# Last layer's bias seeded into the `ps_z` accumulators by TensorE instead of a ScalarE fill

A Trainium2 kernel in raw Bass, reviewed for correctness before it was run.

## The reference

~~~python
import numpy as np
import jax
import jax.numpy as jnp
def _softmax(x, axis=-1):
    return jax.nn.softmax(x, axis=axis)
def _gelu(x):
    return jax.nn.gelu(x, approximate=True)
def _silu(x):
    return jax.nn.silu(x)
def _sigmoid(x):
    return jax.nn.sigmoid(x)
def _layernorm(x, axis=-1, eps=1e-05):
    m = jnp.mean(x, axis=axis, keepdims=True)
    v = jnp.var(x, axis=axis, keepdims=True)
    return (x - m) / jnp.sqrt(v + eps)
def _scatter_add(tgt, idx, src, axis=0):
    return tgt.at[idx].add(src)
def _segment_sum(src, seg, n):
    return jax.ops.segment_sum(src, seg, n)
kernel_name = 'mk_gnn_resnorm_d1_gnn_r64_e00aa3'
def setup_inputs(seed: int=0):
    np.random.seed(seed)
    _w = jnp.asarray
    def _rec_inputs():
        import jax
        import jax.numpy as jnp
        _gk = jax.random.key(seed)
        x = -6.415e-05 + 1 * jax.random.normal(jax.random.fold_in(_gk, 1), (20000, 512), jnp.float32)
        src = jax.random.randint(jax.random.fold_in(_gk, 2), (5000,), 0, 20000, jnp.int32)
        dst = jax.random.randint(jax.random.fold_in(_gk, 3), (5000,), 0, 20000, jnp.int32)
        _o = jnp.argsort(dst, stable=True)
        src = src[_o]
        dst = dst[_o]
        return (x, src, dst)
    x, src, dst = _rec_inputs()
    def _L0_gnn_setup():
        import jax, jax.numpy as jnp
        import numpy as np
        N_NODES = 20000
        N_EDGES = 5000
        D_IN = 512
        D_HID = 512
        EPS = 1e-05
        def _xavier(key, shape):
            fan_in, fan_out = (shape[1], shape[0])
            limit = np.sqrt(6.0 / (fan_in + fan_out)).astype(np.float32)
            return jax.random.uniform(key, shape, jnp.float32, -limit, limit)
        def _sage_conv(h, src, dst, Wl, bl, Wr):
            msg = h[src]
            s = jax.ops.segment_sum(msg, dst, num_segments=N_NODES)
            cnt = jax.ops.segment_sum(jnp.ones((src.shape[0], 1), h.dtype), dst, num_segments=N_NODES)
            agg = s / jnp.maximum(cnt, 1.0)
            return agg @ Wl.T + bl + h @ Wr.T
        def _layer_norm(h, g, b):
            mu = jnp.mean(h, axis=-1, keepdims=True)
            var = jnp.mean((h - mu) ** 2, axis=-1, keepdims=True)
            return (h - mu) * jax.lax.rsqrt(var + EPS) * g + b
        def _prelu(h, a):
            return jnp.where(h >= 0, h, a * h)
        key = jax.random.key(seed)
        ks = jax.random.split(key, 16)
        x = jax.random.normal(ks[0], (N_NODES, D_IN), jnp.float32)
        edge_index = jax.random.randint(ks[1], (2, N_EDGES), 0, N_NODES, jnp.int64)
        dims = [(D_IN, D_HID), (D_HID, D_HID), (D_HID, D_HID)]
        inp = {'x': x, 'edge_index': edge_index}
        for i, (din, dout) in enumerate(dims):
            inp[f'Wl{i}'] = _xavier(ks[2 + 3 * i], (dout, din))
            inp[f'bl{i}'] = jnp.zeros((dout,), jnp.float32)
            inp[f'Wr{i}'] = _xavier(ks[3 + 3 * i], (dout, din))
            inp[f'g{i}'] = jnp.ones((dout,), jnp.float32)
            inp[f'b{i}'] = jnp.zeros((dout,), jnp.float32)
        inp['a_prelu'] = jnp.full((1,), 0.25, jnp.float32)
        return inp
    _L0_gnn_all = _L0_gnn_setup()
    _L0_gnn_in = {k: v for k, v in _L0_gnn_all.items() if k in ('Wl0', 'bl0', 'Wr0', 'g0', 'b0', 'Wl1', 'bl1', 'Wr1', 'g1', 'b1', 'Wl2', 'bl2', 'Wr2', 'g2', 'b2', 'a_prelu')}
    del _L0_gnn_all
    return {'x': x, 'src': src, 'dst': dst, 'L0_gnn_Wl0': _L0_gnn_in['Wl0'], 'L0_gnn_bl0': _L0_gnn_in['bl0'], 'L0_gnn_Wr0': _L0_gnn_in['Wr0'], 'L0_gnn_g0': _L0_gnn_in['g0'], 'L0_gnn_b0': _L0_gnn_in['b0'], 'L0_gnn_Wl1': _L0_gnn_in['Wl1'], 'L0_gnn_bl1': _L0_gnn_in['bl1'], 'L0_gnn_Wr1': _L0_gnn_in['Wr1'], 'L0_gnn_g1': _L0_gnn_in['g1'], 'L0_gnn_b1': _L0_gnn_in['b1'], 'L0_gnn_Wl2': _L0_gnn_in['Wl2'], 'L0_gnn_bl2': _L0_gnn_in['bl2'], 'L0_gnn_Wr2': _L0_gnn_in['Wr2'], 'L0_gnn_g2': _L0_gnn_in['g2'], 'L0_gnn_b2': _L0_gnn_in['b2'], 'L0_gnn_a_prelu': _L0_gnn_in['a_prelu']}
def reference(x, src, dst, L0_gnn_Wl0, L0_gnn_bl0, L0_gnn_Wr0, L0_gnn_g0, L0_gnn_b0, L0_gnn_Wl1, L0_gnn_bl1, L0_gnn_Wr1, L0_gnn_g1, L0_gnn_b1, L0_gnn_Wl2, L0_gnn_bl2, L0_gnn_Wr2, L0_gnn_g2, L0_gnn_b2, L0_gnn_a_prelu):
    import jax
    import jax.numpy as jnp
    def _L0_gnn_ref(x, edge_index, Wl0, bl0, Wr0, g0, b0, Wl1, bl1, Wr1, g1, b1, Wl2, bl2, Wr2, g2, b2, a_prelu):
        import jax, jax.numpy as jnp
        import numpy as np
        N_NODES = 20000
        N_EDGES = 5000
        D_IN = 512
        D_HID = 512
        EPS = 1e-05
        def _xavier(key, shape):
            fan_in, fan_out = (shape[1], shape[0])
            limit = np.sqrt(6.0 / (fan_in + fan_out)).astype(np.float32)
            return jax.random.uniform(key, shape, jnp.float32, -limit, limit)
        def _sage_conv(h, src, dst, Wl, bl, Wr):
            msg = h[src]
            s = jax.ops.segment_sum(msg, dst, num_segments=N_NODES)
            cnt = jax.ops.segment_sum(jnp.ones((src.shape[0], 1), h.dtype), dst, num_segments=N_NODES)
            agg = s / jnp.maximum(cnt, 1.0)
            return agg @ Wl.T + bl + h @ Wr.T
        def _layer_norm(h, g, b):
            mu = jnp.mean(h, axis=-1, keepdims=True)
            var = jnp.mean((h - mu) ** 2, axis=-1, keepdims=True)
            return (h - mu) * jax.lax.rsqrt(var + EPS) * g + b
        def _prelu(h, a):
            return jnp.where(h >= 0, h, a * h)
        src, dst = (edge_index[0], edge_index[1])
        params = [(Wl0, bl0, Wr0, g0, b0), (Wl1, bl1, Wr1, g1, b1), (Wl2, bl2, Wr2, g2, b2)]
        h = x
        residual = 0.0
        for Wl, bl, Wr, g, b in params:
            h = residual + _sage_conv(h, src, dst, Wl, bl, Wr)
            h = _layer_norm(h, g, b)
            h = _prelu(h, a_prelu)
            residual = h
        return h
    edge_index = jnp.stack([src, dst])
    x = _layernorm(x + _L0_gnn_ref(x, edge_index, L0_gnn_Wl0, L0_gnn_bl0, L0_gnn_Wr0, L0_gnn_g0, L0_gnn_b0, L0_gnn_Wl1, L0_gnn_bl1, L0_gnn_Wr1, L0_gnn_g1, L0_gnn_b1, L0_gnn_Wl2, L0_gnn_bl2, L0_gnn_Wr2, L0_gnn_g2, L0_gnn_b2, L0_gnn_a_prelu), axis=-1)
    return x
_drawn_inputs = setup_inputs
def setup_inputs(seed=0):
    import zlib
    import numpy as np
    out = dict(_drawn_inputs(seed))
    spreads = {'L0_gnn_bl0': (0.0, 0.1),
     'L0_gnn_g0': (1.0, 0.2),
     'L0_gnn_b0': (0.0, 0.1),
     'L0_gnn_bl1': (0.0, 0.1),
     'L0_gnn_g1': (1.0, 0.2),
     'L0_gnn_b1': (0.0, 0.1),
     'L0_gnn_bl2': (0.0, 0.1),
     'L0_gnn_g2': (1.0, 0.2),
     'L0_gnn_b2': (0.0, 0.1)}
    factors = {}
    for name, (base, spread) in spreads.items():
        noise = np.random.default_rng([zlib.crc32(name.encode()), seed]).standard_normal(out[name].shape)
        drawn = base * np.exp(spread * noise) if base else spread * noise
        out[name] = jnp.asarray(drawn.astype(out[name].dtype))
    for name, factor in factors.items():
        out[name] = (out[name] * factor).astype(out[name].dtype)
    return out
~~~

## The kernel before

This version passed the check below.

Parts that the change does not touch are left out, as marked.

~~~python
from contextlib import ExitStack
import numpy as np
import concourse.bass as bass
from concourse import mybir
P = 128
ALU = mybir.AluOpType
ACT = mybir.ActivationFunctionType
F32 = mybir.dt.float32
F32R = mybir.dt.float32r
BF16 = mybir.dt.bfloat16
I32 = mybir.dt.int32
L = 3
EPS = 1e-5
FAR = 65536.0
APART = 1048576.0
EDGES = P - 1
def reach(eng, sem, count):
    if count > 0:
        eng.wait_ge(sem, count)
def build_program(nc, x, wT, bl, g, b, a_prelu, ident_in, const_in, edge_cols_in, edge_last_in, edge_rows_in,
                  edge_no_in, out):
    N, D = x.shape
    KC = D // P
    ET = edge_cols_in.shape[2]
    EP = ET * P
    NT = -(-(N + ET) // P)
    assert D == 512 and ET % 2 == 0 and NT > ET and N < 2 ** 15
    edge_units = [(t, t + 1) for t in range(0, ET, 2)]
    plain_units = [tuple(range(t, min(t + 2, NT))) for t in range(ET, NT, 2)]
    UL = len(edge_units) + len(plain_units)
    UNITS = L * UL
    LEAD = len(plain_units) - 2 * len(edge_units) + 1
    assert LEAD >= 20
    ORDER = plain_units[:LEAD]
    for i, tiles in enumerate(edge_units):
        ORDER += [tiles, *plain_units[LEAD + 2 * i:min(LEAD + 2 * i + 2, len(plain_units) - 1)]]
    ORDER += plain_units[-1:]
    assert len(ORDER) == UL
    AHEAD = [sum(len(t) for t in ORDER[:i]) for i in range(UL)]
    EDGE_AT = [l * UL + ORDER.index(tiles) for l in range(L) for tiles in edge_units]
    def here(no):
        l, pos = divmod(no, UL)
        return l == 0 or l == L - 1 and pos % 2 == 0
    class Unit:
        def __init__(self, no):
            self.no = no
            self.exists = 0 <= no < UNITS
            if not self.exists:
                return
            self.l, self.pos = divmod(no, UL)
            self.tiles = ORDER[self.pos]
            self.n = len(self.tiles)
            self.edge = self.tiles[0] < ET
            self.ahead = NT * self.l + AHEAD[self.pos]
            self.upto = self.ahead + self.n
            self.r2, self.r3 = no % 2, no % 3
            self.here = here(no)
            self.shifts = len([n for n in range(no + 1) if here(n) == self.here])
            self.eno = len(edge_units) * self.l + self.tiles[0] // 2
            self.ring, self.lap = self.pos % OB, self.pos // OB
            self.o_ahead, self.o_upto = self.ahead - NT * (L - 1), self.upto - NT * (L - 1)
    def uses(ring, n, below):
        return len(range(ring, below, n))
    h_dram = [nc.dram_tensor(f"h{l + 1}_scratch", [NT * P, D], F32).ap() for l in range(L - 1)]
    xp_dram = nc.dram_tensor("x_by_slot", [NT * P, D], F32).ap()
    node_dram = nc.dram_tensor("node_of_rank", [EP, 1], I32).ap()
    slot_dram = nc.dram_tensor("slot_of_node", [NT * P, 1], I32).ap()
    rowtab_dram = nc.dram_tensor("edge_row_table", [ET, 2 * P], F32).ap()
    with ExitStack() as ctx:
        def sb(name, shape, dt=F32, where=ctx):
            return where.enter_context(nc.sbuf_tensor(name, shape, dt))
        def sem(name):
            return ctx.enter_context(nc.semaphore(name))
        OB = 6
        wide = [P, KC, D]
        w_sb = [None] * (2 * L)
        for w in range(2, 2 * L):
            w_sb[w] = sb(f"w{w}", wide)
        stage = sb("stage", wide)
        w_neg = sb("w_neg", [P, KC])
        ident = sb("ident", [P, P])
        const = sb("const", [P, const_in.shape[1]])
        gain = sb("gain", [P, L, D])
        shift = sb("shift", [P, L, D])
        bias_rows = sb("bias_rows", [P, L, D])
        nought = sb("nought", [P, D], F32R)
        bias_neg = sb("bias_neg", [P, L])
        ones_full = sb("ones_full", [P, P], F32R)
        slope = sb("slope", [P, 1])
        sign = sb("sign", [P, 1])
        minus_half = sb("minus_half", [P, 4])
        eps = sb("eps", [P, 1])
        hin = [sb(f"hin{i}", [P, 2, D]) for i in range(3)]
        hT = [sb(f"hT{i}", [P, 2, KC, P]) for i in range(2)]
        y = [sb(f"y{i}", [P, 2, D]) for i in range(2)]
        hout = [sb(f"hout{i}", [P, 2, D]) for i in range(3)]
        junk = [sb(f"junk{i}", [P, D]) for i in range(2)]
        ssq = [sb(f"ssq{i}", [P, 4]) for i in range(2)]
        veps = [sb(f"veps{i}", [P, 4]) for i in range(2)]
        rstd = [sb(f"rstd{i}", [P, 4]) for i in range(2)]
        osum = [sb(f"osum{i}", [P, 2]) for i in range(OB)]
        oneg = [sb(f"oneg{i}", [P, 2]) for i in range(OB)]
        omove = [sb(f"omove{i}", [P, 2]) for i in range(OB)]
        msg = [sb(f"msg{i}", [P, D]) for i in range(2)]
        rowtab = sb("rowtab", [P, 2, 2, P])
        same = [sb(f"same{i}", [P, P]) for i in range(2)]
        over = [sb(f"over{i}", [P, P]) for i in range(2)]
        sumT = [sb(f"sumT{i}", [P, KC, P]) for i in range(2)]
        edge_cols = sb("edge_cols", [P, 3, ET], I32)
        node_get = sb("node_get", [P, NT], I32)
        node_put = sb("node_put", [P, NT], I32)
        src_slot = sb("src_slot", [P, ET], I32)
        slot_int = sb("slot_int", [P, ET], I32)
        rank_row = sb("rank_row", [P, ET], I32)
        node_found = sb("node_found", [P, ET], I32)
        dcol = sb("dcol", [P, ET])
        ncol = sb("ncol", [P, ET])
        dlast = sb("dlast", [P, ET])
        is_end = sb("is_end", [P, ET])
        apart = sb("apart", [P, ET])
        offs = sb("offs", [P, ET])
        rank = sb("rank", [P, ET])
        total = sb("total", [P, 1])
        fcol = sb("fcol", [P, ET])
        key = [sb(f"key{i}", [P, ET]) for i in range(2)]
        key_int = [sb(f"key_int{i}", [P, ET], I32) for i in range(2)]
        key_part = sb("key_part", [P, ET], I32)
        key_hi = [sb(f"key_hi{i}", [P, ET]) for i in range(2)]
        key_lo = [sb(f"key_lo{i}", [P, ET]) for i in range(2)]
        zeros = sb("zeros", [P, ET])
        HB = 3
        room = sumT[0][:].rearrange("p k n -> p (k n)").bitcast(BF16)
        HW = NT + 1 + P
# ... lines 134 to 147 left out
        TRI, TILE_ROW, PLACE_ROW = 0, P, P + NT + 1
        EDGE_NO, SLOT_NO, DEAD = 2 * P + NT + 1, 2 * P + NT + 1 + ET, 2 * P + 2 * NT + 1 + ET
# ... lines 150 to 158 left out
        ps_t = ctx.enter_context(nc.psum_tensor("ps_t", [P, 2, D], F32))
        ps_z = [ctx.enter_context(nc.psum_tensor(f"ps_z{i}", [P, 2, D], F32)) for i in range(2)]
        ps_s = [ctx.enter_context(nc.psum_tensor(f"ps_s{i}", [P, D], F32)) for i in range(2)]
# ... lines 162 to 165 left out
        W_SLOT = {1: 3, 2: 24, 3: 32, 4: 40, 5: 48}
        W_DIAG = (2, 4)
        BATCH = 8
        BATCHES = -(-ET // BATCH)
        KNOWN_SLOT = [EDGE_AT[BATCH // 2 * b] - 4 for b in range(BATCHES)]
        EARLY, HALF = 18, 11
        NODE_SLOT = [2 + t if t < EARLY else EDGE_AT[(t - EARLY) // 2] + 1 + t % 2 for t in range(ET)]
        PLACES = EDGE_AT[1:HALF] + [T + i for T in EDGE_AT[HALF:len(edge_units)] for i in range(3)] + [UL, UL + 1, UL + 2]
        PUT_SLOT = PLACES[:ET]
        COUNT_SLOT = 0
        COUNTS_A_SLOT = 3
        TABLE_SLOT = COUNT_SLOT + 1 + -(-ET // COUNTS_A_SLOT)
        SRC_AHEAD = 6
        assert all(NODE_SLOT[t] < KNOWN_SLOT[t // BATCH] < PUT_SLOT[t] for t in range(ET)) and TABLE_SLOT + 3 < LEAD - 1 and PUT_SLOT[0] > TABLE_SLOT + 4
        assert len(PUT_SLOT) == ET and PUT_SLOT[-1] + 2 < EDGE_AT[len(edge_units)] - SRC_AHEAD
        def stats(T):
            last, old = Unit(T - 1), Unit(T - 4)
            if old.exists and old.l < L - 1:
                old = Unit(-1)
            return last, old, slice(0 if last.exists else 2, 4 if old.exists else 2)
        ident_in_sem, const_in_sem = sem("ident_in_sem"), sem("const_in_sem")
        cols_in, rows_in, affine_in, bias_in = sem("cols_in"), sem("rows_in"), sem("affine_in"), sem("bias_in")
        stage_in, w_mean, w_moved, w_diag, w_signed = (
            sem("stage_in"), sem("w_mean"), sem("w_moved"), sem("w_diag"), sem("w_signed"))
        bias_mean, bias_moved, seeded, filled = sem("bias_mean"), sem("bias_moved"), sem("seeded"), sem("filled")
        ready, prep, small, row_step = sem("ready"), sem("prep"), sem("small"), sem("row_step")
        split_out, counted, count_read = sem("split_out"), sem("counted"), sem("count_read")
# ... lines 193 to 201 left out
        squared, veps_done, rstd_done = sem("squared"), sem("veps_done"), sem("rstd_done")
        gained, shifted, shifted_here, h_done, affine_signed = (
            sem("gained"), sem("shifted"), sem("shifted_here"), sem("h_done"), sem("affine_signed"))
        rt_in = sem("rt_in")
        m_in = [sem(f"m_in{j}") for j in range(2)]
# ... lines 207 to 213 left out
        def sync_program(sp):
# ... lines 215 to 269 left out
            for l in range(L):
                sp.dma_start(bias_rows[:, l, :], spread(bl[l], P)).then_inc(bias_in, 16)
            sp.dma_start(slope[:], spread(a_prelu, P)).then_inc(affine_in, 16)
            for l in range(L):
# ... lines 274 to 279 left out
            for T in range(-5, UNITS + 3):
                for stage_, ahead in ((store_x, 2), (load_h, 3), (load_residual, -1), (load_rowtab, 5), (store_h, -3)):
                    u = Unit(T + ahead)
                    if u.exists:
                        stage_(u)
# ... lines 285 to 293 left out
        def tensor_program(pe):
            def count_signs(i):
                pe.wait_ge(split_out, i + 1)
                begin, end = i % ET == 0, i % ET == ET - 1
                pe.matmul(signs_a, ones_short[:], tiles_above[i % HB], start=begin, stop=end)
                pe.matmul(signs_b, places_from[i % HB], tiles_above[i % HB], start=begin, stop=end).then_inc(counted, 1)
            def count_tile(i):
                pe.wait_ge(split_out, i + 1)
                above, from_ = tiles_above[i % HB], places_from[i % HB]
                begin, end = i == 0, i == ET - 1
                pe.matmul(count_a, ones_short[:], above[:, 0:NT], start=begin, stop=False)
                pe.matmul(count_a, from_, above[:, 1:NT + 1], start=False, stop=end)
                pe.matmul(count_b, from_, above[:, 0:NT], start=begin, stop=end).then_inc(counted, 1)
            def turn(u):
                if u.l == 0:
                    for j in range(u.n):
                        pe.wait_ge(x_in[u.r3][j], 16 * (u.no // 3 + 1))
                else:
                    pe.wait_ge(h_in[u.r3], 16 * (u.no // 3 + 1 - uses(u.r3, 3, UL)))
                reach(pe, taken, u.no)
                for j in range(u.n):
                    for k in range(KC):
                        mm = pe.transpose(ps_t[:, j, k * P:(k + 1) * P], hin[u.r3][:, j, k * P:(k + 1) * P], ident[:])
                mm.then_inc(turned, 1)
            def sum_messages(u, j):
                if not u.edge:
                    return
                if u.eno == 0:
                    pe.wait_ge(table_done, 3)
                pe.wait_ge(e_same, 2 * u.eno + j + 1)
                pe.wait_ge(m_in[j], 16 * (u.eno + 1))
                reach(pe, e_carry, 2 * u.eno + j - 1)
                for k in range(KC):
                    mm = pe.matmul(ps_s[j][:, k * P:(k + 1) * P], msg[j][:, k * P:(k + 1) * P], same[j][:],
                                   start=True, stop=True)
                mm.then_inc(e_summed, 1)
            def product(acc, a, w, stop):
                for k in range(KC):
                    mm = pe.matmul(acc, a[:, k, :], w_sb[w][:, k, :], start=False, skip_group_check=True,
                                   stop=stop and k == KC - 1)
                return mm
            def product_self(u, j):
                if j >= u.n:
                    return
                if j == 0:
                    pe.wait_ge(taken, u.no + 1)
                    if u.pos == 0:
                        pe.wait_ge(w_moved, KC * (2 * u.l + 1))
                pe.wait_ge(filled, u.ahead + j + 1)
                mm = product(ps_z[u.r2][:, j, :], hT[u.r2][:, j], 2 * u.l, not u.edge)
                if not u.edge:
                    mm.then_inc(z_ready, 1)
            def product_mean(u, j):
                if not u.edge:
                    return
                if u.tiles[0] == 0 and j == 0:
                    pe.wait_ge(w_moved, KC * (2 * u.l + 2))
                pe.wait_ge(e_carry, 2 * u.eno + j + 1)
                product(ps_z[u.r2][:, j, :], sumT[j], 2 * u.l + 1, True).then_inc(z_ready, 1)
            def turn_table(parts):
                for j, (t0, t1) in enumerate(parts):
                    mm = pe.transpose(ps_s[0][0:t1 - t0, j * P:(j + 1) * P], table[:, t0:t1], ident[:])
                mm.then_inc(table_turned, 1)
            pe.wait_ge(ready, 1)
            for acc in ps_z:
                for j in range(2):
                    mm = pe.matmul(acc[:, j, :], ones_full[:], nought[:], start=True, stop=True)
            mm.then_inc(seeded, 1)
            pe.wait_ge(const_in_sem, 16)
            pe.wait_ge(ident_in_sem, 16)
            pe.wait_ge(prep, 3)
            pe.matmul(ends_ahead, tri, is_end[:], start=True, stop=True)
            pe.matmul(ends_in_all, ones_full[:].bitcast(F32), is_end[:], start=True, stop=True).then_inc(small, 1)
            for i in range(ET):
                count_tile(i)
            pe.wait_ge(count_read, 1)
            turn_table([(0, ET)])
            pe.wait_ge(row_step, 4)
            pe.transpose(last_runs, run[:, P - 1:P], ident[0:ET, 0:ET]).then_inc(small, 1)
            pe.wait_ge(row_step, 5)
            pe.transpose(ahead_turned, runs_ahead[0:1, 0:ET], ident[0:1, 0:1]).then_inc(small, 1)
            for T in range(-1, UNITS):
                ahead, u = Unit(T + 1), Unit(T)
                if ahead.exists:
                    turn(ahead)
                for i in range(ET):
                    if T == COUNT_SLOT + 1 + i // COUNTS_A_SLOT:
                        if i == 0:
                            pe.wait_ge(table_done, 1)
                            pe.wait_ge(row_step, 6)
                        count_signs(ET + i)
                if ahead.exists:
                    sum_messages(ahead, 0)
                if u.exists:
# ... lines 388 to 391 left out
                    product_self(u, 1)
                    product_mean(u, 0)
                    product_mean(u, 1)
                if T == TABLE_SLOT + 1:
                    pe.wait_ge(count_read, 2)
                    turn_table([(0, P), (P, NT)])
        def scalar_program(act):
            def center(w, c):
                act.wait_ge(stage_in, 16 * (w + 1))
                if w > 0:
                    act.wait_ge(squared, Unit(W_SLOT[w] + c).ahead)
                reach(act, w_signed, w - 1)
                nc.scalar.activation(junk[0][:], stage[:, c, :], ACT.Identity, scale=-1.0 / D,
                                     accum_out=w_neg[:, c:c + 1]).then_inc(w_mean, 1)
                act.wait_ge(w_mean, KC * w + c + 1)
                nc.scalar.activation(w_sb[w][:, c, :], stage[:, c, :], ACT.Identity,
                                     bias=w_neg[:, c:c + 1]).then_inc(w_moved, 1)
            def center_bias(l):
                rows_, mean = bias_rows[:, l, :], bias_neg[:, l:l + 1]
                nc.scalar.activation(junk[0][:], rows_, ACT.Identity, scale=-1.0 / D, accum_out=mean).then_inc(bias_mean, 1)
                act.wait_ge(bias_mean, l + 1)
                nc.scalar.activation(rows_, rows_, ACT.Identity, bias=mean).then_inc(bias_moved, 1)
            def take(u):
                act.wait_ge(turned, u.no + 1)
                reach(act, z_ready, Unit(u.no - 2).upto if u.no >= 2 else 0)
                nc.scalar.copy(hT[u.r2][:, 0:u.n].rearrange("p j k n -> p (j k n)"),
                               ps_t[:, 0:u.n, :].rearrange("p j d -> p (j d)")).then_inc(taken, 1)
            def square(u, j):
                if j >= u.n:
                    return
                act.wait_ge(z_ready, u.ahead + j + 1)
                reach(act, veps_done, u.no - 1)
                reach(act, squared, Unit(u.no - 1).ahead + j + 1 if u.no > 0 else 0)
                nc.scalar.activation(junk[j][:], ps_z[u.r2][:, j, :], ACT.Square,
                                     accum_out=ssq[u.r2][:, j:j + 1]).then_inc(squared, 1)
            def variance(T):
                last, old, at = stats(T)
                if last.exists:
                    act.wait_ge(squared, last.upto)
                if old.exists:
                    act.wait_ge(o_squared, old.o_upto)
                reach(act, rstd_done, T - 2)
                nc.scalar.activation(veps[(T - 1) % 2][:, at], ssq[(T - 1) % 2][:, at], ACT.Identity, scale=1.0 / D,
                                     bias=eps[:, 0:1]).then_inc(veps_done, 1)
            def fill(u, j):
                if j >= u.n:
                    return
                if u.no >= 2:
                    before = Unit(u.no - 2)
                    act.wait_ge(gained, min(before.ahead + j + 1, before.upto))
                nc.scalar.copy(ps_z[u.r2][:, j, :], bias_rows[:, u.l, :]).then_inc(filled, 1)
            def sign_tile(t):
                i = ET + t
                act.wait_ge(counted, i - HB + 1)
                nc.scalar.activation(tiles_above[i % HB], tile_row, ACT.Sign, bias=key_hi[1][:, t:t + 1])
                nc.scalar.activation(places_from[i % HB], place_row, ACT.Sign,
                                     bias=key_lo[1][:, t:t + 1]).then_inc(split_out, 1)
            def out_square(u, j):
                if u.l < L - 1 or j >= u.n:
                    return
                act.wait_ge(o_mean, u.pos + 1)
                if u.pos == 0:
                    act.wait_ge(w_moved, 2 * L * KC)
                reach(act, veps_done, u.no + 2)
                nc.scalar.activation(stage[:, 2 * u.r2 + j, :], o_sb[u.ring][:, j, :], ACT.Square, bias=oneg[u.ring][:, j:j + 1],
                                     accum_out=ssq[(u.no + 3) % 2][:, 2 + j:3 + j]).then_inc(o_squared, 1)
            def out_norm(u, j):
                if u.l < L - 1 or j >= u.n:
                    return
                act.wait_ge(o_move, u.pos + 1)
                nc.scalar.activation(o_sb[u.ring][:, j, :], o_sb[u.ring][:, j, :], ACT.Identity,
                                     scale=rstd[(u.no + 3) % 2][:, 2 + j:3 + j], bias=omove[u.ring][:, j:j + 1]).then_inc(o_done, 1)
            for c in range(KC):
                center(0, c)
            act.wait_ge(bias_in, 16 * L)
            for l in range(L):
                center_bias(l)
            act.wait_ge(bias_moved, L)
            act.wait_ge(seeded, 1)
            for T in range(-1, UNITS + 4):
                last, ahead, u = Unit(T - 1), Unit(T + 1), Unit(T)
                if last.exists:
                    square(last, 1)
                if 0 < T < UNITS + 4:
                    variance(T)
                if ahead.exists:
                    take(ahead)
                old = Unit(T - 4)
                if old.exists:
                    out_norm(old, 0)
                    out_norm(old, 1)
                if ahead.exists:
                    fill(ahead, 0)
                old = Unit(T - 3)
                if old.exists:
                    out_square(old, 0)
# ... lines 488 to 500 left out
        def gpsimd_program(pool):
# ... lines 502 to 518 left out
            def find_source(u):
                if not u.edge or u.l != 1:
                    return
                if u.tiles[0] == 0:
# ... lines 523 to 526 left out
            def gather_messages(u):
# ... lines 528 to 535 left out
                for j, t in enumerate(u.tiles):
                    index = edge_cols[:, 2, t:t + 1] if u.l == 0 else src_slot[:, t:t + 1]
                    pool.indirect_dma_start(msg[j][:], None, x if u.l == 0 else h_dram[u.l - 1],
                                            bass.IndirectOffsetOnAxis(index, 0)).then_inc(m_in[j], 16)
            def root(T):
                last, old, at = stats(T)
                pool.wait_ge(veps_done, T)
                before, old_before, _ = stats(T - 2)
                if before.exists:
                    pool.wait_ge(gained, before.upto)
                if old_before.exists:
                    pool.wait_ge(o_done, old_before.o_upto)
# ... lines 548 to 553 left out
            def add_shift(u):
                if u.here:
                    return
                if u.shifts == 1:
                    pool.wait_ge(affine_signed, 1)
                pool.wait_ge(gained, u.upto)
                moved = shift[:, u.l:u.l + 1, :].to_broadcast([P, u.n, D])
                nc.gpsimd.tensor_tensor(y[u.r2][:, 0:u.n, :], y[u.r2][:, 0:u.n, :], moved, ALU.add).then_inc(shifted, 1)
            def put_out(u):
                if u.l < L - 1:
                    return
                for j, t in enumerate(u.tiles):
                    pool.wait_ge(o_done, u.o_ahead + j + 1)
                    pool.indirect_dma_start(out, bass.IndirectOffsetOnAxis(node_put[:, t:t + 1], 0),
                                            o_sb[u.ring][:, j, :], None,
                                            bounds_check=N - 1, oob_is_err=False).then_inc(o_put[u.ring][j], 16)
            pool.wait_ge(nodes_known, 1)
            pool.wait_ge(cols_in, 16)
            for T in range(-3, UNITS + 6):
                last = Unit(T - 1)
                if 0 < T < UNITS + 4:
                    root(T)
                old = Unit(T - 5)
                if old.exists:
                    put_out(old)
                for stage_, ahead in ((gather_x, 3), (gather_messages, 3), (find_source, SRC_AHEAD)):
                    u = Unit(T + ahead)
                    if u.exists:
                        stage_(u)
                for t in range(ET):
# ... lines 584 to 588 left out
                    if T == PUT_SLOT[t]:
# ... lines 590 to 593 left out
                        pool.indirect_dma_start(slot_dram, bass.IndirectOffsetOnAxis(node_put[:, t:t + 1], 0),
                                                slot_int[:, t:t + 1], None,
                                                bounds_check=N - 1, oob_is_err=False).then_inc(slots_put, 16)
                for w in W_DIAG:
                    if T == W_SLOT[w] - 2:
# ... lines 599 to 604 left out
        def vector_program(dve):
# ... lines 606 to 625 left out
            def find_edge_nodes(b):
                at = slice(BATCH * b, min(BATCH * (b + 1), ET))
                dve.wait_ge(nodes_found[b], 16 * len(range(ET)[at]))
                then(nc.vector.tensor_copy(offs[:, at], node_found[:, at]))
                then(nc.vector.tensor_tensor(fcol[:, at], dcol[:, at], offs[:, at], ALU.subtract))
                then(nc.vector.tensor_tensor(fcol[:, at], fcol[:, at], is_end[:, at], ALU.mult))
                then(nc.vector.tensor_tensor(offs[:, at], offs[:, at], fcol[:, at], ALU.add))
                then(nc.vector.tensor_scalar(node_get[:, at], offs[:, at], 0.0, float(N - 1), ALU.max, ALU.min))
                nc.vector.tensor_tensor(node_put[:, at], offs[:, at], dead_far[:, at], ALU.add).then_inc(nodes_known, 1)
            def normal(u):
# ... lines 636 to 640 left out
                for j in range(u.n):
                    nc.vector.scalar_tensor_tensor(y[u.r2][:, j, :], ps_z[u.r2][:, j, :], rstd[u.r2][:, j:j + 1],
                                                   gain[:, u.l, :], ALU.mult, ALU.mult).then_inc(gained, 1)
            def sign_affine():
                then(nc.vector.tensor_scalar(sign[:], slope[:], 1.0, -2.0, ALU.is_gt, ALU.mult))
# ... lines 646 to 653 left out
            def add_shift_here(u):
                if not u.here:
                    return
                dve.wait_ge(gained, u.upto)
                moved = shift[:, u.l:u.l + 1, :].to_broadcast([P, u.n, D])
                nc.vector.tensor_tensor(y[u.r2][:, 0:u.n, :], y[u.r2][:, 0:u.n, :], moved, ALU.add).then_inc(shifted_here, 1)
            def prelu(u):
                dve.wait_ge(shifted_here if u.here else shifted, u.shifts)
                if u.no - 3 < UL * (L - 1):
                    reach(dve, h_stored[u.r3], 16 * (u.no // 3))
                nc.vector.scalar_tensor_tensor(hout[u.r3][:, 0:u.n, :], y[u.r2][:, 0:u.n, :], slope[:, 0:1],
                                               y[u.r2][:, 0:u.n, :], ALU.mult, ALU.max).then_inc(h_done, 1)
            def compare(u):
                if not u.edge:
# ... lines 668 to 672 left out
                                                   ALU.is_equal, ALU.mult)
                    nc.vector.scalar_tensor_tensor(same[j][:], rowtab[:, j, 0, :], dcol[:, t:t + 1], rowtab[:, j, 1, :],
                                                   ALU.is_equal, ALU.mult).then_inc(e_same, 1)
            def carry(u, j):
                if not u.edge:
                    return
                dve.wait_ge(e_summed, 2 * u.eno + j + 1)
                if u.eno > 0:
                    before = Unit(EDGE_AT[u.eno - 1])
                    dve.wait_ge(z_ready, before.ahead + j + 1)
                if u.tiles[j] == 0:
                    nc.vector.tensor_copy(sumT[j][:].rearrange("p k n -> p (k n)"), ps_s[j][:]).then_inc(e_carry, 1)
                    return
                if u.eno == 0:
                    dve.wait_ge(slot_stored, 32)
                dve.wait_ge(e_carry, 2 * u.eno + j)
                dve.wait_ge(e_same, 2 * u.eno + 2)
                for k in range(KC):
                    ins = nc.vector.scalar_tensor_tensor(sumT[j][:, k, :], over[j][:], sumT[1 - j][:, k, P - 1:P],
                                                         ps_s[j][:, k * P:(k + 1) * P], ALU.mult, ALU.add)
                ins.then_inc(e_carry, 1)
            def out_sum(u):
                if u.l < L - 1:
                    return
                dve.wait_ge(xr_in[u.ring], 16 * (u.lap + 1))
                dve.wait_ge(h_done, u.no + 1)
                for j in range(u.n):
                    nc.vector.scalar_tensor_tensor(o_sb[u.ring][:, j, :], hout[u.r3][:, j, :], sign[:, 0:1], o_sb[u.ring][:, j, :],
                                                   ALU.mult, ALU.add, accum_out=osum[u.ring][:, j:j + 1]).then_inc(o_summed, 1)
            def out_mean(u):
                if u.l < L - 1:
                    return
                dve.wait_ge(o_summed, u.o_upto)
                nc.vector.tensor_scalar(oneg[u.ring][:, 0:u.n], osum[u.ring][:, 0:u.n], -1.0 / D, None,
                                        ALU.mult).then_inc(o_mean, 1)
            for sums in ssq:
                nc.vector.memset(sums[:], 1.0)
            for sums in osum:
                nc.vector.memset(sums[:], 0.0)
            nc.vector.memset(ones_short[:], 1.0)
            nc.vector.memset(zeros[:], 0.0)
            nc.vector.memset(runs_ahead[:, 0:1], 0.0)
            nc.vector.memset(minus_half[:], -0.5)
            nc.vector.memset(eps[:], EPS)
            nc.vector.memset(nought[:].bitcast(F32), 0.0)
            nc.vector.memset(ones_full[:].bitcast(F32), 1.0).then_inc(ready, 1)
            dve.wait_ge(cols_in, 16)
            then(nc.vector.tensor_copy(dcol[:], edge_cols[:, 0, :]))
            then(nc.vector.tensor_copy(ncol[:], edge_cols[:, 1, :]))
            then(nc.vector.tensor_tensor(is_end[:], dcol[:], ncol[:], ALU.not_equal))
            dve.wait_ge(const_in_sem, 16)
            then(nc.vector.tensor_scalar(apart[:], is_end[:], -APART, APART, ALU.mult, ALU.add))
            then(nc.vector.tensor_copy(tile_row, const[:, TILE_ROW:TILE_ROW + NT + 1]))
            then(nc.vector.tensor_copy(place_row, const[:, PLACE_ROW:PLACE_ROW + P]))
            dve.wait_ge(ready, 1)
            dve.wait_ge(small, 1)
            then(nc.vector.tensor_tensor_scan(offs[:], ends_in_all, zeros[:], 0.0, ALU.add, ALU.add))
            then(nc.vector.tensor_scalar(total[:], offs[:, ET - 1:ET], float(ET), None, ALU.add))
            then(nc.vector.tensor_tensor(rank[:], offs[:], ends_in_all, ALU.subtract))
            then(nc.vector.tensor_tensor(rank[:], rank[:], ends_ahead, ALU.add))
            then(nc.vector.tensor_tensor(fcol[:], dcol[:], rank[:], ALU.subtract))
            then(nc.vector.scalar_tensor_tensor(key[0][:], fcol[:], total[:, 0:1], apart[:], ALU.add, ALU.add))
            split_key(0)
            for i in range(ET):
                split_tile(i)
            then(nc.vector.tensor_scalar(table[:], slot_no, total[:, 0:1], None, ALU.subtract))
            dve.wait_ge(counted, ET)
            then(nc.vector.tensor_tensor(table[:], table[:], count_a, ALU.add))
            steps[0] += 1
            nc.vector.tensor_tensor(table[:], table[:], count_b, ALU.subtract).then_inc(prep, 1)
            dve.wait_ge(prep, steps[0])
            then(nc.vector.tensor_copy(node_put[:, ET:NT], table[:, ET:NT]))
            nc.vector.tensor_scalar(node_get[:, ET:NT], table[:, ET:NT], float(N - 1), None, ALU.min).then_inc(nodes_known, 1)
            nc.vector.tensor_copy(slot_int[:], slot_no[:, 0:ET]).then_inc(count_read, 1)
            then(nc.vector.tensor_tensor(fcol[:], edge_no_col, rank[:], ALU.subtract))
            then(nc.vector.tensor_scalar(fcol[:], fcol[:], total[:, 0:1], float(EP - 1), ALU.add, ALU.min))
            then(nc.vector.tensor_copy(rank_row[:], fcol[:]))
            dve.wait_ge(table_turned, 1)
            nc.vector.tensor_copy(table_int[0:ET, 0, :], ps_s[0][0:ET, 0:P]).then_inc(table_done, 1)
            then(nc.vector.tensor_tensor(key[1][:], dcol[:], apart[:], ALU.add))
            split_key(1)
            then(nc.vector.tensor_scalar(key_hi[1][:], key_hi[1][:], -1.0, -0.5, ALU.mult, ALU.add))
            nc.vector.tensor_scalar(key_lo[1][:], key_lo[1][:], -1.0, 0.5, ALU.mult, ALU.add).then_inc(keys_known, 1)
            dve.wait_ge(rows_in, 16 * 3)
            then_row(nc.vector.tensor_copy(rowf, edge_rows))
            then_row(nc.vector.tensor_tensor(first, rowf[:, 0, :], rowf[:, 1, :], ALU.not_equal))
            then_row(nc.vector.tensor_tensor(first, first, edge_no, ALU.mult))
            then_row(nc.vector.tensor_tensor_scan(run, first, first, 0.0, ALU.max, ALU.max))
            dve.wait_ge(small, 2)
            then_row(nc.vector.tensor_tensor_scan(runs_ahead[:, 1:ET + 1], last_runs, zeros[0:1, :],
                                                  0.0, ALU.max, ALU.max))
# ... lines 764 to 774 left out
            for T in range(-1, UNITS + 3):
                last, ahead, u = Unit(T - 1), Unit(T + 1), Unit(T)
                old = Unit(T - 3)
                if old.exists:
                    prelu(old)
# ... lines 780 to 784 left out
                if last.exists:
                    normal(last)
                    add_shift_here(last)
                if Unit(T + 3).exists:
                    compare(Unit(T + 3))
                for w, at in W_SLOT.items():
                    if T == at - 1 and w > 1:
# ... lines 792 to 815 left out
def kernel(**inputs):
    import concourse.bacc as bacc
    from concourse.bass_utils import run_bass_kernel_spmd
    nc = bacc.Bacc("TRN2", target_bir_lowering=False, num_devices=1)
    arrays = {}
    def given(name, array):
        array = np.ascontiguousarray(array)
        arrays[f"in_{name}"] = array
        return nc.dram_tensor(f"in_{name}", array.shape, mybir.dt.from_np(array.dtype), kind="ExternalInput").ap()
    x_in, src_in, dst_in = inputs["x"], np.asarray(inputs["src"]), np.asarray(inputs["dst"])
    N, E = x_in.shape[0], src_in.shape[0]
    ET = -(-E // EDGES)
    ET += ET % 2
    NT = -(-(N + ET) // P)
    per_layer = lambda name: [given(f"{name}{l}", inputs[f"L0_gnn_{name}{l}"]) for l in range(L)]
    def tiled(vector, fill, end):
        full = np.full(ET * EDGES, fill, vector.dtype)
        full[:E] = vector
        full = full.reshape(ET, EDGES)
        return np.concatenate([full, full[:, -1:] if end is None else np.full((ET, 1), end, vector.dtype)], 1)
    after = np.append(dst_in[1:], np.int32(-5)).astype(np.int32)
    ahead = np.append(np.int32(-6), dst_in[:-1]).astype(np.int32)
# ... lines 838 to 845 left out
    same_row = lambda row: np.tile(np.asarray(row, np.float32), (P, 1))
# ... lines 847 to 856 left out
    out = nc.dram_tensor("out", x.shape, F32, kind="ExternalOutput").ap()
# ... lines 858 to 863 left out
~~~

## The change

The change takes the bias fill of the last layer off ScalarE, which in that layer also carries the output square and output norm. For `u.l == L - 1`, TensorE opens each accumulation group itself. One matmul of `first_row` (ones in partition 0, zeros elsewhere) with the replicated bias rows and `start=True` writes the bias to every partition of the bank, and the existing products accumulate onto it. TensorE now waits directly on `gained`, which frees the bank; the first two layers keep the ScalarE fill.

~~~diff
--- before.py
+++ after.py
@@ -83,8 +83,9 @@
         gain = sb("gain", [P, L, D])
         shift = sb("shift", [P, L, D])
         bias_rows = sb("bias_rows", [P, L, D])
         nought = sb("nought", [P, D], F32R)
+        first_row = sb("first_row", [P, P])
         bias_neg = sb("bias_neg", [P, L])
         ones_full = sb("ones_full", [P, P], F32R)
         slope = sb("slope", [P, 1])
         sign = sb("sign", [P, 1])
@@ -338,9 +339,14 @@
                 if j == 0:
                     pe.wait_ge(taken, u.no + 1)
                     if u.pos == 0:
                         pe.wait_ge(w_moved, KC * (2 * u.l + 1))
-                pe.wait_ge(filled, u.ahead + j + 1)
+                if u.l < L - 1:
+                    pe.wait_ge(filled, u.ahead + j + 1)
+                else:
+                    before = Unit(u.no - 2)
+                    pe.wait_ge(gained, min(before.ahead + j + 1, before.upto))
+                    pe.matmul(ps_z[u.r2][:, j, :], first_row[:], bias_rows[:, u.l, :], start=True, stop=False)
                 mm = product(ps_z[u.r2][:, j, :], hT[u.r2][:, j], 2 * u.l, not u.edge)
                 if not u.edge:
                     mm.then_inc(z_ready, 1)
             def product_mean(u, j):
@@ -433,9 +439,9 @@
                 reach(act, rstd_done, T - 2)
                 nc.scalar.activation(veps[(T - 1) % 2][:, at], ssq[(T - 1) % 2][:, at], ACT.Identity, scale=1.0 / D,
                                      bias=eps[:, 0:1]).then_inc(veps_done, 1)
             def fill(u, j):
-                if j >= u.n:
+                if j >= u.n or u.l == L - 1:
                     return
                 if u.no >= 2:
                     before = Unit(u.no - 2)
                     act.wait_ge(gained, min(before.ahead + j + 1, before.upto))
@@ -714,8 +720,10 @@
             nc.vector.memset(runs_ahead[:, 0:1], 0.0)
             nc.vector.memset(minus_half[:], -0.5)
             nc.vector.memset(eps[:], EPS)
             nc.vector.memset(nought[:].bitcast(F32), 0.0)
+            nc.vector.memset(first_row[:], 0.0)
+            nc.vector.memset(first_row[0:1, :], 1.0)
             nc.vector.memset(ones_full[:].bitcast(F32), 1.0).then_inc(ready, 1)
             dve.wait_ge(cols_in, 16)
             then(nc.vector.tensor_copy(dcol[:], edge_cols[:, 0, :]))
             then(nc.vector.tensor_copy(ncol[:], edge_cols[:, 1, :]))
~~~

## The check

The check is the build for the chip, then a run in the instruction-level simulator with its race detector on. The run must end, and the outputs must be finite and agree with the reference within bounds. The ways it can end:

A. it passes
B. a data race: two accesses to the same memory (SBUF, PSUM or DRAM) that nothing orders, a PSUM bank conflict among them
C. a semaphore race: a wait that different increments can meet, or an increment or clear that is not ordered with a wait and can change what the wait sees
D. deadlock or hang: instructions wait on each other for ever, whether the build finds the cycle, the simulator stops, or the run times out
E. NaN or inf turns up in an output or on the way
F. wrong values: finite, but they differ from the reference by more than the check allows
G. a read of memory that was never written or still holds another tile's data, or an access out of bounds
H. the build refuses the kernel: no space, an operand or instruction that the hardware rules do not allow, or a check of the builder such as low-precision accumulation
I. the chip stops the program with an error

## The review, before the run

**Reuse of `ps_z`.** In the last layer TensorE waits `gained >= min(before.ahead + j + 1, before.upto)` with `before = Unit(u.no - 2)`. This is the wait that `fill` made for the same bank. `gained` is raised by the `normal` op that reads bank j. That op uses `rstd`, whose chain runs back through `veps_done` and `squared`, so ScalarE's square of the old unit has also finished. A one-tile `before` is handled by `min`. Safe.

**PSUM bits.** `ps_z[i]` is `[P, 2, D]` fp32, one 2 KiB bank per j. Per the Trainium skill's "PSUM — Partial Sum Buffer", a starting matmul clears only its own bank's bits. The new matmul writes all 512 columns and 128 partitions, so the later `start=False` products add. For edge units, self 0, self 1, mean 0 and mean 1 touch only their own banks. No later layer needs the old seeding.

**Group check.** The new matmul has `start=True, stop=False` and no `skip_group_check`, while the products that close the group carry `skip_group_check=True`. If skipping also ignores `stop`, the group could look open at the next start. This is a smaller doubt.

**Numerics.** 1.0 times row 0 plus zeros times finite rows gives the fp32 bias. All rows of `bias_rows` hold the same vector. Safe.

**`bias_rows` write to TensorE read.** ScalarE passes `act.wait_ge(bias_moved, L)` before any `take` or `fill`, and TensorE waits on `taken` and on `filled` in layers 0 and 1. Ordered.

**Semaphore counts.** `filled` now stops at 2·NT = 314 (NT = 157, ET = 40). Its shown waiter is restricted to `u.l < L - 1` and asks at most 314. Safe.

**Deadlock.** `filled(u, j)` already required the same `gained` value, so TensorE waits for nothing new and ScalarE waits for less. `gained(u - 2)` needs TensorE through unit u - 2's products, the transposes through unit u - 1 (through unit u where that is an edge unit) and the earlier message sums. Safe.

**Waits ScalarE loses.** `take` is held by `z_ready`, `square` by `z_ready`, `veps_done` and `squared`, and `variance` by `rstd_done`. None relied on the fill's `gained` wait.

**Space.** `first_row` costs 512 bytes per partition. The visible tensors come to about 128 KiB, and the hidden weights and `o_sb` should still leave room.

**Initialising `first_row`: the least trusted place.** VectorE issues `nc.vector.memset(first_row[:], 0.0)` and then `nc.vector.memset(first_row[0:1, :], 1.0)`. They overlap on partition 0, 512 bytes. The first has no `then_inc`, and no wait stands between them. TensorE's read is covered by `ready`, which a later VectorE memset raises, but `ready` does not order the two writes against each other.

The earlier memsets in that run touch disjoint memory, so they are no precedent. Elsewhere the kernel guards write after write on a single engine. `square` waits `reach(act, squared, Unit(u.no - 1).ahead + j + 1 ...)`, and the only buffer that wait can protect is `junk[j]`, which ScalarE itself wrote one unit earlier. `center` waits on `squared` before it rewrites `junk[0]`. Dependent VectorE set-up ops go through `then(...)`.

The Trainium skill's "VectorE: DVE Perf Modes" says that VectorE's drain does not make a same-engine dependence safe without a semaphore, though its measurement is of read after write. A detector that goes by semaphores has nothing to order these two writes. In-order execution would probably leave the right values, so the expected failure is a race report, not wrong output. The fix is a semaphore wait between the memsets.

Chances: A 29%, B 56%, C 1%, D 2%, E 1%, F 3%, G 1%, H 6%, I 1%.

Forecast: B

## The result

The version failed with a data race.

~~~text
RaceCondition: Single-core race (core 0)
WRITE(first_row) without proper synchronization with prior op WRITE(first_row) which is DVE instruction #15, but this WRITE is only synchronized with DVE instructions through #0.
Prior Instruction I-16774 : DVE Memset out=[dt.float32@first_row_set:[[128, 128], [1, 128]]] mode=Const constant=0 
Current Instruction I-16775 : DVE Memset out=[dt.float32@first_row_set:[[128, 1], [1, 128]]] mode=Const constant=1065353216 
~~~

## The repair

A later version passed the same check. Against the failing version:

~~~diff
--- before.py
+++ after.py
@@ -339,19 +339,19 @@
                 if j == 0:
                     pe.wait_ge(taken, u.no + 1)
                     if u.pos == 0:
                         pe.wait_ge(w_moved, KC * (2 * u.l + 1))
                 if u.l < L - 1:
                     pe.wait_ge(filled, u.ahead + j + 1)
                 else:
                     before = Unit(u.no - 2)
                     pe.wait_ge(gained, min(before.ahead + j + 1, before.upto))
-                    pe.matmul(ps_z[u.r2][:, j, :], first_row[:], bias_rows[:, u.l, :], start=True, stop=False)
+                    pe.matmul(ps_z[u.r2][:, j, :], first_row[:], bias_rows[:, u.l, :], start=True, stop=True)
                 mm = product(ps_z[u.r2][:, j, :], hT[u.r2][:, j], 2 * u.l, not u.edge)
                 if not u.edge:
                     mm.then_inc(z_ready, 1)
             def product_mean(u, j):
                 if not u.edge:
                     return
                 if u.tiles[0] == 0 and j == 0:
                     pe.wait_ge(w_moved, KC * (2 * u.l + 2))
                 pe.wait_ge(e_carry, 2 * u.eno + j + 1)
@@ -716,29 +716,29 @@
             for sums in osum:
                 nc.vector.memset(sums[:], 0.0)
             nc.vector.memset(ones_short[:], 1.0)
             nc.vector.memset(zeros[:], 0.0)
             nc.vector.memset(runs_ahead[:, 0:1], 0.0)
             nc.vector.memset(minus_half[:], -0.5)
             nc.vector.memset(eps[:], EPS)
             nc.vector.memset(nought[:].bitcast(F32), 0.0)
             nc.vector.memset(first_row[:], 0.0)
-            nc.vector.memset(first_row[0:1, :], 1.0)
             nc.vector.memset(ones_full[:].bitcast(F32), 1.0).then_inc(ready, 1)
             dve.wait_ge(cols_in, 16)
             then(nc.vector.tensor_copy(dcol[:], edge_cols[:, 0, :]))
             then(nc.vector.tensor_copy(ncol[:], edge_cols[:, 1, :]))
             then(nc.vector.tensor_tensor(is_end[:], dcol[:], ncol[:], ALU.not_equal))
             dve.wait_ge(const_in_sem, 16)
             then(nc.vector.tensor_scalar(apart[:], is_end[:], -APART, APART, ALU.mult, ALU.add))
             then(nc.vector.tensor_copy(tile_row, const[:, TILE_ROW:TILE_ROW + NT + 1]))
             then(nc.vector.tensor_copy(place_row, const[:, PLACE_ROW:PLACE_ROW + P]))
             dve.wait_ge(ready, 1)
+            nc.vector.memset(first_row[0:1, :], 1.0)
             dve.wait_ge(small, 1)
             then(nc.vector.tensor_tensor_scan(offs[:], ends_in_all, zeros[:], 0.0, ALU.add, ALU.add))
             then(nc.vector.tensor_scalar(total[:], offs[:, ET - 1:ET], float(ET), None, ALU.add))
             then(nc.vector.tensor_tensor(rank[:], offs[:], ends_in_all, ALU.subtract))
             then(nc.vector.tensor_tensor(rank[:], rank[:], ends_ahead, ALU.add))
             then(nc.vector.tensor_tensor(fcol[:], dcol[:], rank[:], ALU.subtract))
             then(nc.vector.scalar_tensor_tensor(key[0][:], fcol[:], total[:, 0:1], apart[:], ALU.add, ALU.add))
             split_key(0)
             for i in range(ET):
~~~

## Which parts matter

Each of these was run through the same check:

- only the part of the repair at lines 348 to 348 (from `pe.matmul(ps_z[u.r2][:, j, :], first_row[:], bias_rows[:, u.l, :], sta`) of the failing version: failed with a data race, as before
- only the part of the repair at lines 736 to 736 (from `dve.wait_ge(small, 1)`) of the failing version: failed with a data race, as before
- the repair without its part at lines 725 to 725 (from `nc.vector.memset(first_row[0:1, :], 1.0)`) of the failing version: failed with a data race, as before
- the repair without its part at lines 736 to 736 (from `dve.wait_ge(small, 1)`) of the failing version: gave wrong values ("output 0 (20000, 512): relative error 4.937e-02 (under 2e-2 is asked for); farthest at (5227, 312): -0.23877641558647156 for 0.05811246857047081")

## Why

The fault is the pair of lines in the VectorE program

`nc.vector.memset(first_row[:], 0.0)`
`nc.vector.memset(first_row[0:1, :], 1.0)`

Both write partition 0 of `first_row`, 128 fp32 columns or 512 bytes. The first carries no `then_inc`, and no wait stands between the two. Program order on VectorE does not count as ordering for the race detector here.

The message fits this by count. The set-up memsets before the pair are two for `ssq`, six for `osum` (OB = 6), then `ones_short`, `zeros`, `runs_ahead`, `minus_half`, `eps` and `nought`, which makes 14. The memset of the whole `first_row` is therefore the fifteenth, the message's "DVE instruction #15". The current instruction has one partition and constant 1065353216, which is 0x3F800000, fp32 1.0, so it is the second line. "only synchronized with DVE instructions through #0" says that VectorE had waited for none of its own instructions by then. The fourteen earlier memsets also ran without waits, but they touch separate memory.

The `ready` increment on the following `ones_full` memset does not help. It orders what comes after a wait on `ready`, and the second write stands before both the increment and the wait.

The repair has three parts. The part at line 725 deletes the early write of ones. The part at line 736 issues it again after `dve.wait_ge(ready, 1)`. `ready` is raised by the `ones_full` memset, which follows the zeroing memset on the same engine, so the wait covers the zeroing. TensorE reads `first_row` only in the last layer, after `pe.wait_ge(gained, ...)`, and `gained` is raised by VectorE instructions that come much later in program order than the moved memset. The read is therefore ordered too, and the full repair passed.

The runs show that these two parts belong together. With line 736 alone, or with lines 348 and 736 but not 725, the early pair remains and the race is reported as before. With lines 348 and 725 but not 736, no race is reported, but row 0 stays zero. The last layer then gets no bias, and the relative error is 4.937e-02 against the 2e-2 asked for. The repair is a cure and not a silencing, because a real semaphore wait now separates the two writes.

The part at line 348, `stop=False` to `stop=True`, has nothing to do with the race: alone it fails as before. Whether the version needs it for another reason is not settled. Every failing run that kept `stop=False` ended at the race, and lines 725 and 736 without 348 were not run. The skill's PSUM page says that `last_mm` has no observable effect on hardware, so the change may matter only to a builder's or simulator's group check, or not at all. The older seed matmul also uses `start=True, stop=True` before the same `skip_group_check=True` products.

## On a chip

Harm on a chip is possible but not shown. The Trainium skill's "VectorE: DVE Perf Modes" says the drain after a VectorE instruction does not make a same-engine read after write safe, but it measures no write after write, and two in-order memsets may well leave the right bytes. If the ones were lost altogether, the last layer would lose its bias, which the run without line 736 puts at a relative error of 4.937e-02 in the simulator.

## The review in hindsight

The review chose B and named the exact pair of lines. The deciding step was to separate what `ready` orders from what it does not: "`ready` does not order the two writes against each other". A second step supported it: the review found that the kernel already guards write after write on one engine, through the `squared` wait that can only protect `junk[j]`. It also dismissed the earlier unguarded memsets as precedent, since they touch disjoint memory.

The doubt about `stop=False` was rightly ranked lower. The repair does change that flag, but no run shows that it was needed. The proposed fix, a semaphore wait between the memsets, is what the repair does by way of the existing `ready` wait.

## What to carry to other kernels

When a change builds a constant by clearing a whole buffer and then overwriting part of it, the two writes overlap, and in code with hand-written semaphores they need a wait or an explicit drain between them even when both run on VectorE. A semaphore raised after both writes protects the readers, not the second write. An existing wait further down the same engine's program can serve if it covers the clearing write and the second write is moved behind it. Check then that every reader is still ordered after the moved write, since a semaphore raised before it no longer covers it. The early copy must also be deleted, since adding the late one alone left the race.
